# A change to a kernel

A Trainium2 kernel in Tile for eight cores. Each change is traced through the code before it is run; then its result is given, and at the end why.

## The inputs

From the reference program:

~~~python
kernel_name = 'mk_sandwich_d1_jaxref_r4_b61a87'
_drawn_inputs = setup_float32
def setup_float32(seed: int=0):
    np.random.seed(seed)
    _w = jnp.asarray
    def _L0_attn_setup():
        import jax, jax.numpy as jnp
        import numpy as np
        N_IN = 256
        KSIZE = 31
        PAD_L = 30
        HEADS = 16
        key = jax.random.key(0)
        k1, k2 = jax.random.split(key)
        B, T, C = (2, 512, N_IN)
        x = jax.random.normal(k1, (B, T, C), dtype=jnp.float32)
        w_lin = jax.random.normal(k2, (HEADS * KSIZE, C), dtype=jnp.float32) * (1.0 / np.sqrt(C))
        return {'x': x, 'w_lin': w_lin}
    _L0_attn_in = _L0_attn_setup()
    def _L0_ffn_setup():
        import jax, jax.numpy as jnp
        import numpy as np
        HIDDEN = 256
        MOE_FF = 128
        SHARED_FF = 704
        NUM_EXPERTS = 16
        TOP_K = 2
        NORM_TOPK = True
        key = jax.random.key(0)
        ks = jax.random.split(key, 8)
        s = 0.02
        return {'layer_input': jax.random.normal(ks[0], (1, 512, HIDDEN), dtype=jnp.float32), 'gate_w': jax.random.normal(ks[1], (NUM_EXPERTS, HIDDEN), dtype=jnp.float32) * s, 'w_gate_up': jax.random.normal(ks[2], (NUM_EXPERTS, HIDDEN, 2 * MOE_FF), dtype=jnp.float32) * s, 'w_down': jax.random.normal(ks[3], (NUM_EXPERTS, MOE_FF, HIDDEN), dtype=jnp.float32) * s, 'shared_w_gate': jax.random.normal(ks[4], (SHARED_FF, HIDDEN), dtype=jnp.float32) * s, 'shared_w_up': jax.random.normal(ks[5], (SHARED_FF, HIDDEN), dtype=jnp.float32) * s, 'shared_w_down': jax.random.normal(ks[6], (HIDDEN, SHARED_FF), dtype=jnp.float32) * s, 'shared_gate_w': jax.random.normal(ks[7], (1, HIDDEN), dtype=jnp.float32) * s}
    _L0_ffn_in = _L0_ffn_setup()
    _d = {'L0_attn_x': _L0_attn_in['x'], 'L0_attn_w_lin': _L0_attn_in['w_lin'], 'L0_ffn_gate_w': _L0_ffn_in['gate_w'], 'L0_ffn_w_gate_up': _L0_ffn_in['w_gate_up'], 'L0_ffn_w_down': _L0_ffn_in['w_down'], 'L0_ffn_shared_w_gate': _L0_ffn_in['shared_w_gate'], 'L0_ffn_shared_w_up': _L0_ffn_in['shared_w_up'], 'L0_ffn_shared_w_down': _L0_ffn_in['shared_w_down'], 'L0_ffn_shared_gate_w': _L0_ffn_in['shared_gate_w']}
    _x0 = _d['L0_attn_x']
    _d['L0_attn_x'] = jax.random.normal(jax.random.fold_in(jax.random.key(0), 1), (4, 2048, 256), dtype=_x0.dtype)
    del _x0
    return _d
def setup_float32(seed=0):
    import zlib
    import numpy as np
    out = dict(_drawn_inputs(seed))
    spreads = {}
    factors = {}
    for name, (base, spread) in spreads.items():
        noise = np.random.default_rng([zlib.crc32(name.encode()), seed]).standard_normal(out[name].shape)
        drawn = base * np.exp(spread * noise) if base else spread * noise
        out[name] = jnp.asarray(drawn.astype(out[name].dtype))
    for name, factor in factors.items():
        out[name] = (out[name] * factor).astype(out[name].dtype)
    return out
def setup_inputs():
    return {k: jnp.asarray(v).astype(jnp.bfloat16) for k, v in setup_float32(0).items()}
~~~

## The kernel

This version passes the check below.

~~~python
import ml_dtypes
import numpy as np
import concourse.bass as bass
import concourse.tile as tile
from concourse import mybir
from concourse.libnrt import (
    PhysicalAddress,
    get_dma_mask_from_physical,
    logical_to_physical_core_id,
)
from contextlib import ExitStack
BF = mybir.dt.bfloat16
HF = mybir.dt.float16
F32 = mybir.dt.float32
AF = mybir.ActivationFunctionType
OP = mybir.AluOpType
AX = mybir.AxisListType
NT = 8
CT = 2
NCH = NT // CT
N = CT * 128
H, K, R = 16, 31, 16
ROW = 544
SKR = 1026
NSK = 4
EPS = 1e-5
NE = 16
POOL = mybir.EngineType.Pool
def input_shard_spec():
    return {}
def sub(ap, off, dims):
    return bass.AP(ap.tensor, ap.offset + off, [list(ap.ap[0])] + [list(d) for d in dims])
def kernel(tc: tile.TileContext, ins: dict, outs: list) -> None:
    nc = tc.nc
    x = ins["L0_attn_x"][:].flatten_outer_dims()
    w_lin = ins["L0_attn_w_lin"][:]
    gate_w = ins["L0_ffn_gate_w"][:]
    w_gu = ins["L0_ffn_w_gate_up"][:]
    w_dn = ins["L0_ffn_w_down"][:]
    sw_g = ins["L0_ffn_shared_w_gate"][:]
    sw_u = ins["L0_ffn_shared_w_up"][:]
    sw_d = ins["L0_ffn_shared_w_down"][:]
    sgw = ins["L0_ffn_shared_gate_w"][:]
    out = outs[0][:].flatten_outer_dims()
    flags_np = np.repeat((np.arange(8) % 2).astype(np.float32), 32).reshape(256, 1)
    flags_t = nc.inline_tensor(flags_np)
    idh_t = nc.inline_tensor(np.eye(128, dtype=np.float16))
    idb_t = nc.inline_tensor(np.eye(128, dtype=np.float32).astype(ml_dtypes.bfloat16))
    xnd = nc.dram_tensor("xnd", [32 + NT * 128, ROW], HF)
    sk = [nc.dram_tensor(f"sk{i}", [128, SKR], HF) for i in range(NSK)]
    cbd = [nc.dram_tensor(f"cbd{i}", [NE, CT, 128], HF) for i in range(NCH)]
    with ExitStack() as st:
        P = lambda name, bufs, **kw: st.enter_context(tc.tile_pool(name=name, bufs=bufs, **kw))
        const = P("const", 1)
        big = P("big", 1)
        wk = P("wk", 3)
        small = P("small", 6)
        psA = P("psA", 2, space=bass.MemoryType.PSUM)
        psG = P("psG", 4, space=bass.MemoryType.PSUM)
        psC = P("psC", 2, space=bass.MemoryType.PSUM)
        land = big.tile([128, 8, NT, 256], BF, name="land")
        cc = st.enter_context(
            tc.collective(replica_groups=[list(range(8))], shared_outs=[land[:]], sems=NCH)
        )
        st.enter_context(tc.manual_schedule())
        pid = nc.sync.partition_id()
        idb = const.tile([128, 128], BF, name="idb")
        idh = const.tile([128, 128], HF, name="idh")
        wl = const.tile([124, 4, 256], BF, name="wl")
        xt = [big.tile([128, n, 256], BF, name=f"xt{i}") for i, n in enumerate((2, 3, 3))]
        XT = [xt[0][:, 0, :], xt[0][:, 1, :]] + [xt[1][:, i, :] for i in range(3)] + [xt[2][:, i, :] for i in range(3)]
        xh = const.tile([32, 256], BF, name="xh")
        fl = const.tile([32, 1], F32, name="fl")
        nc.scalar.dma_start(idb[:], idb_t[:])
        nc.scalar.dma_start(wl[:], w_lin.rearrange("(i f) c -> f i c", f=124))
        nc.scalar.dma_start(idh[:], idh_t[:])
        xsrc = x[bass.ds(pid * 1024, 1024), :].rearrange("(t p) c -> p t c", p=128)
        nc.sync.dma_start(xt[0][:], xsrc[:, 0:2, :])
        nc.sync.dma_start(xh[:], x[bass.ds((pid * 1024 + 8160) % 8192, 32), :])
        nc.sync.dma_start(fl[:], flags_t[bass.ds(pid * 32, 32), :])
        nc.sync.dma_start(xt[1][:], xsrc[:, 2:5, :])
        nc.sync.dma_start(xt[2][:], xsrc[:, 5:8, :])
        mhalf = const.tile([128, CT], F32, name="mhalf")
        nc.gpsimd.memset(mhalf[:], -0.5)
        zt = const.tile([128, SKR], HF, name="zt")
        nc.gpsimd.memset(zt[:], 0.0)
        for i in range(NSK):
            nc.scalar.dma_start(sk[i][:], zt[:])
        xnp = [big.tile([128, ROW], HF, name=f"xnp{g}") for g in range(NT)]
        xnh = const.tile([32, ROW], HF, name="xnh")
        def ones_view(ap):
            return sub(ap, 16, [[289, 2], [34, 8]])
        nc.vector.memset(xnh[:], 0.0)
        nc.vector.memset(ones_view(xnh[:]), 1.0)
        for g in range(NT):
            nc.vector.memset(xnp[g][:], 0.0)
            nc.vector.memset(ones_view(xnp[g][:]), 1.0)
        gw = const.tile([17, 256], BF, name="gw")
        swg = const.tile([128, 6, 256], BF, name="swg")
        swu = const.tile([128, 6, 256], BF, name="swu")
        swd = const.tile([128, 2, 704], BF, name="swd")
        wgu = [big.tile([128, 4, 2, 256], BF, name=f"wgu{q}") for q in range(4)]
        wdn = [big.tile([128, 4, 256], BF, name=f"wdn{q}") for q in range(4)]
        weight_loads = [
            lambda: nc.sync.dma_start(swg[:, 0:5, :], sw_g[0:640, :].rearrange("(i f) c -> f i c", f=128)),
            lambda: nc.sync.dma_start(swg[0:64, 5, :], sw_g[640:704, :]),
            lambda: nc.sync.dma_start(swu[:, 0:5, :], sw_u[0:640, :].rearrange("(i f) c -> f i c", f=128)),
            lambda: nc.sync.dma_start(swu[0:64, 5, :], sw_u[640:704, :]),
            lambda: nc.sync.dma_start(swd[:], sw_d.rearrange("(i d) f -> d i f", d=128)),
            lambda: nc.sync.dma_start(gw[0:16, :], gate_w),
            lambda: nc.sync.dma_start(gw[16:17, :], sgw),
        ]
        for q in range(4):
            weight_loads.append(lambda q=q: nc.sync.dma_start(
                wgu[q][:], w_gu[q * 4:q * 4 + 4].rearrange("e (i d) f -> d e i f", d=128)))
            weight_loads.append(lambda q=q: nc.sync.dma_start(
                wdn[q][:], w_dn[q * 4:q * 4 + 4].rearrange("e f d -> f e d")))
        def next_load(k=1):
            for _ in range(k):
                if weight_loads:
                    weight_loads.pop(0)()
        wlT = const.tile([128, 2, 8, K, 2], BF, name="wlT")
        for c in range(2):
            ps = psA.tile([128, 4 * 124], BF, name="ps_wl", tag="a")
            for i in range(4):
                nc.tensor.transpose(ps[:, i * 124:(i + 1) * 124], wl[:, i, c * 128:(c + 1) * 128], idb[0:124, 0:124])
            nc.scalar.copy(
                sub(wlT[:], c * K * H, [[1, 2], [2 * K, 8], [2, K]]),
                ps[:].rearrange("p (a h k) -> p a h k", a=2, k=K),
            )
        def rstd_of(mv, n, parts=128):
            ve = small.tile([128, CT], F32, name="ve", tag="ve")
            rs = small.tile([128, CT], F32, name="rs", tag="rs", bufs=20)
            nc.vector.tensor_scalar(
                out=ve[:parts, 0:n], in0=mv[:parts, 0:n, 1], scalar1=EPS, scalar2=None, op0=OP.add
            )
            nc.gpsimd.tensor_tensor(
                out=rs[:parts, 0:n], in0=ve[:parts, 0:n], in1=mhalf[:parts, 0:n], op=OP.pow
            )
            return rs
        def stats(mv, i, src, parts=128):
            s6 = small.tile([128, 6], F32, name="s6", tag="s6")
            nc.vector.bn_stats(out=s6[:parts], in_=src)
            nc.vector.bn_aggr(out=mv[:parts, i, :], in_=s6[:parts])
        y = [big.tile([128, 256], F32, name=f"y{t}") for t in range(NT)]
        shift = [big.tile([128, CT], F32, name=f"shift{c}") for c in range(NCH)]
        xn2T = [big.tile([128, 2, N], HF, name=f"xn2T{i}") for i in range(NCH)]
        comb = [big.tile([128, NE, CT], HF, name=f"comb{i}") for i in range(NCH)]
        sg = [big.tile([128, CT], F32, name=f"sg{c}") for c in range(NCH)]
        A = {}
        def halo_stats():
            mvh = small.tile([128, 1, 2], F32, name="mvh", tag="mvh")
            stats(mvh, 0, xh[:], 32)
            A["h"] = (mvh, rstd_of(mvh, 1, 32))
        def halo_norm():
            mvh, rsh = A["h"]
            nc.vector.tensor_mul(rsh[:32, 0:1], rsh[:32, 0:1], fl[:])
            nc.vector.tensor_scalar(
                out=sub(xnh[:], 0, [[289, 2], [34, 8], [1, 16]]),
                in0=xh[:].rearrange("p (a h r) -> p a h r", a=2, h=8),
                scalar1=mvh[:32, 0, 0:1], scalar2=rsh[:32, 0:1], op0=OP.subtract, op1=OP.mult,
            )
            nc.sync.dma_start(xnd[0:32, :], xnh[:])
        def A_stats(t):
            mv = small.tile([128, 1, 2], F32, name="mv1", tag="mv1")
            stats(mv, 0, XT[t])
            A[t] = (mv, rstd_of(mv, 1))
        def A_norm(t):
            mv, rs = A[t]
            xn = wk.tile([128, 256], HF, name="xn", tag="xn")
            nc.vector.tensor_scalar(
                out=xn[:], in0=XT[t], scalar1=mv[:, 0, 0:1], scalar2=rs[:, 0:1],
                op0=OP.subtract, op1=OP.mult,
            )
            nc.gpsimd.tensor_scalar(
                out=sub(xnp[t][:], 0, [[289, 2], [34, 8], [1, 16]]),
                in0=XT[t].rearrange("p (a h r) -> p a h r", a=2, h=8),
                scalar1=mv[:, 0, 0:1], scalar2=rs[:, 0:1], op0=OP.subtract, op1=OP.mult,
            )
            pt = psA.tile([128, 2, 128], HF, name="pt", tag="a")
            for a in range(2):
                nc.tensor.transpose(pt[:, a, :], xn[:, a * 128:(a + 1) * 128], idh[:])
            xT = wk.tile([128, 2, 128], HF, name="xT", tag="xT")
            nc.scalar.copy(xT[:], pt[:])
            lg = psG.tile([128, 8, K, 2], F32, name="lg", tag="g")
            for a in range(2):
                nc.tensor.matmul(
                    lg[:].rearrange("p h k b -> p (h k b)"), xT[:, a, :],
                    wlT[:, a, :, :, :].rearrange("p h k b -> p (h k b)"),
                    start=(a == 0), stop=(a == 1),
                )
            A[t] = lg
        def xnd_write(t):
            nc.sync.dma_start(xnd[32 + t * 128:32 + (t + 1) * 128, :], xnp[t][:])
        XW, BAND = {}, {}
        def xw_read(t):
            xw = wk.tile([128, 4, 272], HF, name="xw", tag="xw", bufs=NT)
            nc.sync.dma_start(xw[:], bass.AP(xnd, t * 128 * ROW, [[272, 128], [32 * ROW, 4], [1, 272]]))
            XW[t] = xw
        def A_soft(t):
            lg = A.pop(t)
            mx = small.tile([128, 8, 2], F32, name="mx", tag="mx")
            nc.vector.tensor_reduce(
                out=mx[:], in_=lg[:].rearrange("p h k b -> p h b k"), axis=AX.X, op=OP.max
            )
            ls = wk.tile([128, 8, K, 2], F32, name="ls", tag="ls")
            nc.vector.tensor_tensor(
                out=ls[:], in0=lg[:], in1=mx[:].unsqueeze(2).to_broadcast([128, 8, K, 2]), op=OP.subtract,
            )
            E = wk.tile([128, K * H], HF, name="E", tag="E", bufs=4)
            nc.scalar.activation(E[:], ls[:].rearrange("p h k b -> p (h k b)"), AF.Exp)
            nc.scalar.dma_start(
                bass.AP(sk[t % NSK], 4, [[SKR, 128], [128, 8], [1, 2 * K]]),
                E[:].rearrange("p (h f) -> p h f", h=8),
            )
        def band_read(t):
            band = wk.tile([128, 1024], HF, name="band", tag="band", bufs=6)
            nc.sync.dma_start(band[:], bass.AP(sk[t % NSK], 0, [[32 * SKR, 4], [1024, 32], [1, 1024]]))
            BAND[t] = band
        B = {}
        def B1(t):
            pb = psA.tile([128, 8, 128], HF, name="pb", tag="a")
            for hp in range(8):
                nc.tensor.transpose(pb[:, hp, :], BAND[t][:, 128 * hp:128 * hp + 128], idh[:])
            bT = wk.tile([128, 8, 128], HF, name="bT", tag="bT")
            nc.scalar.copy(bT[:], pb[:])
            B[t] = bT
        def B2(t):
            bT = B[t]
            cps = psA.tile([128, 8, 2, 17], F32, name="cps", tag="a")
            for q in range(4):
                for hp in range(8):
                    nc.tensor.matmul(
                        cps[32 * q:32 * q + 32, hp, :, :].rearrange("p a r -> p (a r)"),
                        bT[:, hp, 32 * q:32 * q + 32],
                        XW[t][:, q, 34 * hp:34 * hp + 34],
                        start=True, stop=True,
                    )
            rz = small.tile([128, 8, 2], F32, name="rz", tag="rz")
            nc.vector.reciprocal(rz[:], cps[:, :, :, 16])
            at = wk.tile([128, 256], F32, name="at", tag="at")
            nc.vector.tensor_tensor(
                out=at[:].rearrange("p (a h r) -> p a h r", a=2, h=8),
                in0=cps[:].rearrange("p h a r -> p a h r")[:, :, :, 0:16],
                in1=rz[:].rearrange("p h a -> p a h").unsqueeze(3).to_broadcast([128, 2, 8, 16]),
                op=OP.mult,
            )
            mv = small.tile([128, 1, 2], F32, name="mva", tag="mva")
            stats(mv, 0, at[:])
            B[t] = (at, mv, rstd_of(mv, 1))
        def B3(t):
            at, mv, rs = B[t]
            c, tt = t // CT, t % CT
            nc.vector.scalar_tensor_tensor(
                out=y[t][:], in0=at[:], scalar=rs[:, 0:1], in1=XT[t], op0=OP.mult, op1=OP.add,
            )
            mv2 = small.tile([128, 1, 2], F32, name="mv2", tag="mv2")
            stats(mv2, 0, y[t][:])
            rs2 = rstd_of(mv2, 1)
            nc.vector.tensor_mul(shift[c][:, tt:tt + 1], mv[:, 0, 0:1], rs[:, 0:1])
            B[t] = (mv2, rs2)
        def B4(t):
            mv2, rs2 = B[t]
            c, tt = t // CT, t % CT
            xn2 = wk.tile([128, 256], HF, name="xn2", tag="xn2")
            nc.vector.tensor_scalar(
                out=xn2[:], in0=y[t][:], scalar1=mv2[:, 0, 0:1], scalar2=rs2[:, 0:1],
                op0=OP.subtract, op1=OP.mult,
            )
            p2 = psA.tile([128, 2, 128], HF, name="p2", tag="a")
            for a in range(2):
                nc.tensor.transpose(p2[:, a, :], xn2[:, a * 128:(a + 1) * 128], idh[:])
            nc.scalar.copy(xn2T[c][:, :, tt * 128:(tt + 1) * 128], p2[:])
        def B5(t):
            c, tt = t // CT, t % CT
            pr = psA.tile([128, 17], F32, name="pr", tag="a")
            for a in range(2):
                nc.tensor.matmul(
                    pr[:], xn2T[c][:, a, tt * 128:(tt + 1) * 128], gwT[:, a, :],
                    start=(a == 0), stop=(a == 1),
                )
            lr = small.tile([128, 18], F32, name="lr", tag="lr")
            nc.vector.tensor_copy(lr[:, 0:17], pr[:])
            m8 = small.tile([128, 8], F32, name="m8", tag="m8")
            nc.vector.max(out=m8[:], in_=lr[:, 0:16])
            nc.vector.tensor_sub(lr[:, 17:18], m8[:, 0:1], m8[:, 1:2])
            th = small.tile([128, 2], F32, name="th", tag="th")
            nc.scalar.activation(th[:], lr[:, 16:18], AF.Tanh, scale=0.5)
            B[t] = (lr, m8, th)
        def B6(t):
            lr, m8, th = B[t]
            c, tt = t // CT, t % CT
            w2 = small.tile([128, 1], F32, name="w2", tag="w2")
            nc.vector.tensor_scalar(
                out=w2[:], in0=th[:, 1:2], scalar1=-0.5, scalar2=0.5, op0=OP.mult, op1=OP.add)
            c1 = small.tile([128, 16], F32, name="c1", tag="c1")
            c2 = small.tile([128, 16], F32, name="c2", tag="c2")
            nc.vector.tensor_scalar(
                out=c1[:], in0=lr[:, 0:16], scalar1=m8[:, 0:1], scalar2=th[:, 1:2], op0=OP.is_ge, op1=OP.mult)
            nc.vector.tensor_scalar(
                out=c2[:], in0=lr[:, 0:16], scalar1=m8[:, 1:2], scalar2=w2[:], op0=OP.is_ge, op1=OP.mult)
            nc.vector.tensor_add(comb[c][:, :, tt], c1[:], c2[:])
            nc.vector.tensor_scalar(
                out=sg[c][:, tt:tt + 1], in0=th[:, 0:1], scalar1=0.5, scalar2=0.5, op0=OP.mult, op1=OP.add)
        CB = {}
        def B7(c):
            pc = psA.tile([CT * NE, 128], HF, name="pc", tag="a")
            nc.tensor.transpose(pc[:], comb[c][:].rearrange("p e t -> p (e t)"), idh[:])
            cT = wk.tile([CT * NE, 128], HF, name="cT", tag="cT")
            nc.vector.tensor_copy(cT[:], pc[:])
            nc.sync.dma_start(cbd[c][:].rearrange("e t n -> (e t) n"), cT[:])
            cb = wk.tile([128, NE, N], HF, name="cb", tag="cb", bufs=2)
            nc.sync.dma_start(
                cb[:].rearrange("p e n -> p (e n)"), bass.AP(cbd[c], 0, [[0, 128], [1, NE * N]]))
            CB[c] = cb
        gwT = const.tile([128, 2, 17], BF, name="gwT")
        sgT = const.tile([128, 2, 704], BF, name="sgT")
        suT = const.tile([128, 2, 704], BF, name="suT")
        sdT = const.tile([128, 6, 256], BF, name="sdT")
        def wt_gate():
            ps = psA.tile([128, 2, 32], BF, name="ps_g", tag="a")
            for c in range(2):
                nc.tensor.transpose(ps[:, c, 0:17], gw[:, c * 128:(c + 1) * 128], idb[0:17, 0:17])
            nc.scalar.copy(gwT[:], ps[:, :, 0:17])
        def wt_gu(src, dst, c):
            ps = psA.tile([128, 704], BF, name="ps_s", tag="a")
            for i in range(6):
                n = 128 if i < 5 else 64
                nc.tensor.transpose(ps[:, i * 128:i * 128 + n], src[0:n, i, c * 128:(c + 1) * 128], idb[0:n, 0:n])
            nc.scalar.copy(dst[:, c, :], ps[:])
        def wt_d(c):
            ps = psA.tile([128, 6, 128], BF, name="ps_d", tag="a")
            for i in range(6):
                n = 128 if i < 5 else 64
                nc.tensor.transpose(ps[0:n, i, :], swd[:, c, i * 128:i * 128 + n], idb[:])
            nc.scalar.copy(sdT[:, 0:5, c * 128:(c + 1) * 128], ps[:, 0:5, :])
            nc.scalar.copy(sdT[0:64, 5, c * 128:(c + 1) * 128], ps[0:64, 5, :])
        pend = []
        ACC = {}
        def gu(ps_, lhs, c, m, n):
            for a in range(2):
                nc.tensor.matmul(ps_[0:n, m, :], lhs(a), xn2T[c][:, a, :], start=(a == 0), stop=(a == 1))
        def down(key, h, m, w, n, first, last):
            acc = ACC[key]
            for t in range(CT):
                nc.tensor.matmul(
                    acc[:, t, :], h[0:n, m, t * 128:(t + 1) * 128], w,
                    start=first and t == 0, stop=last, skip_group_check=True,
                )
        def shared_step(c, i):
            pg = psG.tile([128, 2, N], F32, name="pg", tag="g")
            pu = psG.tile([128, 2, N], F32, name="pu", tag="g")
            blocks = [(2 * i + m, 128 if 2 * i + m < 5 else 64) for m in range(2)]
            for m, (b, n) in enumerate(blocks):
                gu(pg, lambda a: sgT[:, a, b * 128:b * 128 + n], c, m, n)
            for m, (b, n) in enumerate(blocks):
                gu(pu, lambda a: suT[:, a, b * 128:b * 128 + n], c, m, n)
            s = wk.tile([128, 2, N], HF, name="s", tag="s", bufs=4)
            h = wk.tile([128, 2, N], HF, name="h", tag="h", bufs=4)
            parts = [(slice(0, 2), 128)] if i < 2 else [(slice(0, 1), 128), (slice(1, 2), 64)]
            for ms, n in parts:
                nc.scalar.activation(s[0:n, ms, :], pg[0:n, ms, :], AF.Silu)
            for ms, n in parts:
                nc.vector.tensor_mul(h[0:n, ms, :], pu[0:n, ms, :], s[0:n, ms, :])
            def downs():
                if i == 0:
                    ACC["s", c] = psC.tile([128, CT, 256], F32, name="acc", tag="acc")
                for m, (b, n) in enumerate(blocks):
                    down(("s", c), h, m, sdT[0:n, b, :], n, b == 0, b == 5)
                if i == 2:
                    acc = ACC["s", c]
                    shs = wk.tile([128, CT, 256], F32, name="shs", tag="shs", bufs=2)
                    for t in range(CT):
                        nc.scalar.activation(shs[:, t, :], acc[:, t, :], AF.Copy, scale=sg[c][:, t:t + 1])
                    ACC["h", c] = shs
            pend.append(downs)
        def expert_step(c, i):
            pg = psG.tile([128, 2, N], F32, name="pg", tag="g")
            pu = psG.tile([128, 2, N], F32, name="pu", tag="g")
            es = (2 * i, 2 * i + 1)
            for m, e in enumerate(es):
                gu(pg, lambda a: wgu[e // 4][:, e % 4, a, 0:128], c, m, 128)
            for m, e in enumerate(es):
                gu(pu, lambda a: wgu[e // 4][:, e % 4, a, 128:256], c, m, 128)
            s = wk.tile([128, 2, N], HF, name="s", tag="s", bufs=4)
            nc.scalar.activation(s[:], pg[:], AF.Silu)
            pc2 = wk.tile([128, 2, N], HF, name="pc2", tag="pc2", bufs=3)
            nc.vector.tensor_mul(pc2[:], pu[:], CB[c][:, 2 * i:2 * i + 2, :])
            h = wk.tile([128, 2, N], HF, name="h", tag="h", bufs=4)
            nc.gpsimd.tensor_mul(h[:], pc2[:], s[:])
            def downs():
                if i == 0:
                    ACC["e", c] = psC.tile([128, CT, 256], F32, name="acc", tag="acc")
                for m, e in enumerate(es):
                    down(("e", c), h, m, wdn[e // 4][:, e % 4, :], 128, e == 0, e == NE - 1)
            pend.append(downs)
        FT = {}
        def F1(c):
            acc, shs = ACC["e", c], ACC["h", c]
            f = wk.tile([128, CT, 256], F32, name="f", tag="f", bufs=2)
            mv3 = small.tile([128, CT, 2], F32, name="mv3", tag="mv3")
            for t in range(CT):
                nc.vector.tensor_add(f[:, t, :], acc[:, t, :], shs[:, t, :])
                stats(mv3, t, f[:, t, :])
            FT[c] = (f, mv3, rstd_of(mv3, CT))
        def F2(c):
            f, mv3, rs3 = FT[c]
            b3 = small.tile([128, CT], F32, name="b3", tag="b3")
            nc.vector.tensor_mul(b3[:], mv3[:, :, 0], rs3[:])
            nc.vector.tensor_add(b3[:], b3[:], shift[c][:])
            ot = wk.tile([128, CT, 256], BF, name="ot", tag="ot", bufs=NCH)
            for t in range(CT):
                z = wk.tile([128, 256], F32, name="z", tag="z")
                nc.vector.scalar_tensor_tensor(
                    out=z[:], in0=f[:, t, :], scalar=rs3[:, t:t + 1], in1=y[c * CT + t][:],
                    op0=OP.mult, op1=OP.add,
                )
                nc.vector.tensor_scalar(
                    out=ot[:, t, :], in0=z[:], scalar1=b3[:, t:t + 1], scalar2=None, op0=OP.subtract
                )
            FT[c] = ot
        arrivals = sum(
            bin(get_dma_mask_from_physical(
                logical_to_physical_core_id(r), logical_to_physical_core_id(0)
            )).count("1") for r in range(1, 8)
        )
        def send(c):
            ot = FT[c]
            for arm in tc.SwitchCoreId([POOL], n=256):
                me = arm.logical % 8
                if me == 0:
                    if c == 0:
                        cc.wait_entry_barrier(synchronizes=[land[:]])
                    nc.gpsimd.dma_start(
                        out[c * N:(c + 1) * N, :].rearrange("(t p) d -> p t d", p=128), ot[:]
                    )
                else:
                    dst = logical_to_physical_core_id(arm.logical - me, arm.node_id_4)
                    pa = PhysicalAddress.from_phys(dst, node_id=arm.node_id_4)
                    cc.remote_dma(
                        land[:, me, c * CT:(c + 1) * CT, :], ot[:], remote_sem=cc.sems[c],
                        pid=pa.pnc, routing_id=pa.rid,
                        dma_engine_mask=get_dma_mask_from_physical(arm.pa.phys, dst),
                    )
        def recv(c):
            for arm in tc.SwitchCoreId([POOL], n=256):
                if arm.logical % 8 == 0:
                    cc.wait_inc(cc.sems[c], arrivals, acquire=[land[:, 1:8, c * CT:(c + 1) * CT, :]])
                    for t in range(CT):
                        tok = c * CT + t
                        nc.gpsimd.dma_start(
                            out.rearrange("(r t p) d -> p t r d", r=8, p=128)[:, tok, 1:8, :],
                            land[:, 1:8, tok, :],
                        )
        A_stats(0)
        A_stats(1)
        halo_stats()
        A_norm(0)
        xnd_write(0)
        halo_norm()
        A_stats(2)
        A_norm(1)
        xnd_write(1)
        next_load(1)
        for t in range(2, NT + 4):
            if t + 1 < NT:
                A_stats(t + 1)
            if t - 2 < NT:
                A_soft(t - 2)
            if t < NT:
                A_norm(t)
                xnd_write(t)
            if t - 2 < NT:
                xw_read(t - 2)
            if 0 <= t - 4:
                band_read(t - 4)
            next_load(2)
            if t == 4:
                wt_gu(swg, sgT, 0)
            if t == 5:
                wt_gu(swg, sgT, 1)
            if t == 7:
                wt_gu(swu, suT, 0)
                wt_gu(swu, suT, 1)
            if t == 8:
                wt_gate()
                wt_d(0)
                wt_d(1)
        next_load(99)
        def attn_pair(c):
            t0, t1 = c * CT, c * CT + 1
            return [lambda f=f, t=t: f(t) for f in (B1, B2, B3, B4, B5, B6) for t in (t0, t1)] + [lambda: B7(c)]
        for f in attn_pair(0):
            f()
        side = []
        for c in range(NCH):
            if c + 1 < NCH:
                side += attn_pair(c + 1)
            for k in range(11):
                if k < 3:
                    shared_step(c, k)
                else:
                    expert_step(c, k - 3)
                if len(pend) > 2:
                    pend.pop(0)()
                if c > 0 and k == 1:
                    F1(c - 1)
                    F2(c - 1)
                    send(c - 1)
                if c > 0 and k == 8:
                    recv(c - 1)
                left = 11 - k
                for _ in range(-(-len(side) // left)):
                    if side:
                        side.pop(0)()
        while pend:
            pend.pop(0)()
        F1(NCH - 1)
        F2(NCH - 1)
        send(NCH - 1)
        recv(NCH - 1)
~~~

## The check

Each version is built for the chip and then run in the instruction-level simulator with its race detector on. The run must end, and the outputs must be finite and agree with the reference within bounds. A version can fail by a data race, a semaphore race, a deadlock, NaN or inf, wrong values, a read of memory that it has not written, or a refusal by the build. The simulator fills memory that was never written with NaN and refuses most reads of bytes that still belong to an earlier tile. Tile gives a tile its slot at its first write; tiles of one tag take their slots in the order in which the code first writes them, while other ready work may be reordered; a deadlock over slots is found when the kernel is built.

## Change 1, to the kernel above

~~~diff
--- before.py
+++ after.py
@@ -20,9 +20,8 @@
 NCH = NT // CT
 N = CT * 128
 H, K, R = 16, 31, 16
-ROW = 544
-SKR = 1026
-NSK = 4
+ROW = 272
+NW = 4
 EPS = 1e-5
 NE = 16
 POOL = mybir.EngineType.Pool
@@ -47,7 +46,6 @@
     idh_t = nc.inline_tensor(np.eye(128, dtype=np.float16))
     idb_t = nc.inline_tensor(np.eye(128, dtype=np.float32).astype(ml_dtypes.bfloat16))
     xnd = nc.dram_tensor("xnd", [32 + NT * 128, ROW], HF)
-    sk = [nc.dram_tensor(f"sk{i}", [128, SKR], HF) for i in range(NSK)]
     cbd = [nc.dram_tensor(f"cbd{i}", [NE, CT, 128], HF) for i in range(NCH)]
     with ExitStack() as st:
         P = lambda name, bufs, **kw: st.enter_context(tc.tile_pool(name=name, bufs=bufs, **kw))
@@ -82,18 +80,17 @@
         nc.sync.dma_start(xt[2][:], xsrc[:, 5:8, :])
         mhalf = const.tile([128, CT], F32, name="mhalf")
         nc.gpsimd.memset(mhalf[:], -0.5)
-        zt = const.tile([128, SKR], HF, name="zt")
-        nc.gpsimd.memset(zt[:], 0.0)
-        for i in range(NSK):
-            nc.scalar.dma_start(sk[i][:], zt[:])
+        band = [big.tile([128, 1024], HF, name=f"band{i}") for i in range(NW)]
+        xw = [big.tile([128, 4, 2, 136], HF, name=f"xw{i}") for i in range(NW)]
+        for i in range(NW):
+            nc.gpsimd.memset(band[i][:], 0.0)
+            nc.vector.memset(xw[i][:], 0.0)
         xnp = [big.tile([128, ROW], HF, name=f"xnp{g}") for g in range(NT)]
         xnh = const.tile([32, ROW], HF, name="xnh")
         def ones_view(ap):
-            return sub(ap, 16, [[289, 2], [34, 8]])
-        nc.vector.memset(xnh[:], 0.0)
+            return sub(ap, 16, [[17, 16]])
         nc.vector.memset(ones_view(xnh[:]), 1.0)
         for g in range(NT):
-            nc.vector.memset(xnp[g][:], 0.0)
             nc.vector.memset(ones_view(xnp[g][:]), 1.0)
         gw = const.tile([17, 256], BF, name="gw")
         swg = const.tile([128, 6, 256], BF, name="swg")
@@ -156,7 +153,7 @@
             mvh, rsh = A["h"]
             nc.vector.tensor_mul(rsh[:32, 0:1], rsh[:32, 0:1], fl[:])
             nc.vector.tensor_scalar(
-                out=sub(xnh[:], 0, [[289, 2], [34, 8], [1, 16]]),
+                out=sub(xnh[:], 0, [[136, 2], [17, 8], [1, 16]]),
                 in0=xh[:].rearrange("p (a h r) -> p a h r", a=2, h=8),
                 scalar1=mvh[:32, 0, 0:1], scalar2=rsh[:32, 0:1], op0=OP.subtract, op1=OP.mult,
             )
@@ -173,7 +170,7 @@
                 op0=OP.subtract, op1=OP.mult,
             )
             nc.gpsimd.tensor_scalar(
-                out=sub(xnp[t][:], 0, [[289, 2], [34, 8], [1, 16]]),
+                out=sub(xnp[t][:], 0, [[136, 2], [17, 8], [1, 16]]),
                 in0=XT[t].rearrange("p (a h r) -> p a h r", a=2, h=8),
                 scalar1=mv[:, 0, 0:1], scalar2=rs[:, 0:1], op0=OP.subtract, op1=OP.mult,
             )
@@ -192,11 +189,14 @@
             A[t] = lg
         def xnd_write(t):
             nc.sync.dma_start(xnd[32 + t * 128:32 + (t + 1) * 128, :], xnp[t][:])
-        XW, BAND = {}, {}
         def xw_read(t):
-            xw = wk.tile([128, 4, 272], HF, name="xw", tag="xw", bufs=NT)
-            nc.sync.dma_start(xw[:], bass.AP(xnd, t * 128 * ROW, [[272, 128], [32 * ROW, 4], [1, 272]]))
-            XW[t] = xw
+            w = xw[t % NW]
+            pitch = w[:].ap[0][0]
+            for a in range(2):
+                nc.sync.dma_start(
+                    w[a:128:2, :, a, :],
+                    bass.AP(xnd, t * 128 * ROW + a * 136, [[ROW, 64], [32 * ROW, 4], [1, 136]]),
+                )
         def A_soft(t):
             lg = A.pop(t)
             mx = small.tile([128, 8, 2], F32, name="mx", tag="mx")
@@ -209,19 +209,19 @@
             )
             E = wk.tile([128, K * H], HF, name="E", tag="E", bufs=4)
             nc.scalar.activation(E[:], ls[:].rearrange("p h k b -> p (h k b)"), AF.Exp)
-            nc.scalar.dma_start(
-                bass.AP(sk[t % NSK], 4, [[SKR, 128], [128, 8], [1, 2 * K]]),
-                E[:].rearrange("p (h f) -> p h f", h=8),
-            )
-        def band_read(t):
-            band = wk.tile([128, 1024], HF, name="band", tag="band", bufs=6)
-            nc.sync.dma_start(band[:], bass.AP(sk[t % NSK], 0, [[32 * SKR, 4], [1024, 32], [1, 1024]]))
-            BAND[t] = band
+            bd = band[t % NW][:]
+            pitch = bd.ap[0][0]
+            for q in range(4):
+                eng = nc.scalar if q < 2 else nc.sync
+                eng.dma_start(
+                    bass.AP(bd.tensor, bd.offset + 32 * q * pitch + 4, [[pitch + 2, 32], [128, 8], [1, 2 * K]]),
+                    E[32 * q:32 * q + 32, :].rearrange("p (h f) -> p h f", h=8),
+                )
         B = {}
         def B1(t):
             pb = psA.tile([128, 8, 128], HF, name="pb", tag="a")
             for hp in range(8):
-                nc.tensor.transpose(pb[:, hp, :], BAND[t][:, 128 * hp:128 * hp + 128], idh[:])
+                nc.tensor.transpose(pb[:, hp, :], band[t % NW][:, 128 * hp:128 * hp + 128], idh[:])
             bT = wk.tile([128, 8, 128], HF, name="bT", tag="bT")
             nc.scalar.copy(bT[:], pb[:])
             B[t] = bT
@@ -233,7 +233,7 @@
                     nc.tensor.matmul(
                         cps[32 * q:32 * q + 32, hp, :, :].rearrange("p a r -> p (a r)"),
                         bT[:, hp, 32 * q:32 * q + 32],
-                        XW[t][:, q, 34 * hp:34 * hp + 34],
+                        xw[t % NW][:, q, :, 17 * hp:17 * hp + 17],
                         start=True, stop=True,
                     )
             rz = small.tile([128, 8, 2], F32, name="rz", tag="rz")
@@ -452,6 +452,9 @@
                             out.rearrange("(r t p) d -> p t r d", r=8, p=128)[:, tok, 1:8, :],
                             land[:, 1:8, tok, :],
                         )
+        def attn_in(t):
+            A_soft(t)
+            xw_read(t)
         A_stats(0)
         A_stats(1)
         halo_stats()
@@ -462,31 +465,22 @@
         A_norm(1)
         xnd_write(1)
         next_load(1)
-        for t in range(2, NT + 4):
+        for t in range(2, NT + 2):
             if t + 1 < NT:
                 A_stats(t + 1)
-            if t - 2 < NT:
-                A_soft(t - 2)
+            if t - 2 < NW:
+                attn_in(t - 2)
             if t < NT:
                 A_norm(t)
                 xnd_write(t)
-            if t - 2 < NT:
-                xw_read(t - 2)
-            if 0 <= t - 4:
-                band_read(t - 4)
             next_load(2)
-            if t == 4:
-                wt_gu(swg, sgT, 0)
-            if t == 5:
-                wt_gu(swg, sgT, 1)
-            if t == 7:
-                wt_gu(swu, suT, 0)
-                wt_gu(swu, suT, 1)
-            if t == 8:
-                wt_gate()
-                wt_d(0)
-                wt_d(1)
         next_load(99)
+        wt_gate()
+        for c in range(2):
+            wt_gu(swg, sgT, c)
+            wt_gu(swu, suT, c)
+        for c in range(2):
+            wt_d(c)
         def attn_pair(c):
             t0, t1 = c * CT, c * CT + 1
             return [lambda f=f, t=t: f(t) for f in (B1, B2, B3, B4, B5, B6) for t in (t0, t1)] + [lambda: B7(c)]
@@ -509,8 +503,7 @@
                     send(c - 1)
                 if c > 0 and k == 8:
                     recv(c - 1)
-                left = 11 - k
-                for _ in range(-(-len(side) // left)):
+                for _ in range(2):
                     if side:
                         side.pop(0)()
         while pend:
~~~

### Trace

1. The hunks, in order.
- Constants: `ROW` 544 to 272; `SKR` and `NSK` go; `NW = 4` is new.
- The DRAM tensors `sk` go.
- `zt` and the `sk` clears go. Four persistent `band{i}` [128,1024] and four `xw{i}` [128,4,2,136] come, zeroed by gpsimd and vector. `ones_view` steps 17 over 16 places; the zero memsets of `xnh` and `xnp` go.
- `halo_norm` and `A_norm` write at pitches 136 and 17.
- `xw_read` becomes two DMAs into `xw[t % NW]`, one per parity of partition.
- `A_soft` writes `E` straight into `band[t % NW]` by four skewed DMAs; `band_read` goes.
- `B1` and `B2` index `band[t % NW]` and `xw[t % NW]`.
- `attn_in(t)` is `A_soft(t)` plus `xw_read(t)`.
- The front loop runs `range(2, NT + 2)`, calling `attn_in(t - 2)` only under `if t - 2 < NW:`; weight transposes move after it.
- `side` pops two entries per step.

2. Is every column of `xnp` written without its zero memset? Data goes to 136a + 17h + r with r in 0..15, the ones to 16 + 17i for i in 0..15. Together these are 16 groups of 17, exactly 272 columns, the last being 16 + 255 = 271. `xnh` has the same cover over its 32 partitions. Closed by `sub(ap, 16, [[17, 16]])`.

3. Does `xw_read` rebuild the old layout? Formerly partition 2j+a took half a of row j, with head pair hp at 34*hp and half a shifted by 17. Now `w[a:128:2, :, a, :]` puts columns 136a to 136a+135 of row t*128 + j + 32q into partition 2j+a, plane a. The other plane stays zero from `nc.vector.memset(xw[i][:], 0.0)`. The operand `xw[t % NW][:, q, :, 17 * hp:17 * hp + 17]` gives 2 by 17 = 34 columns, as `cps` expects. It is a [128,2,17] moving operand against a flattened 34-column output: the counts agree, and dim 0 steps one row. Whether the builder insists on equal rank is not shown by the code.

4. Are the rows of `xnd` there in time? `xw_read(0)` reads rows 0 to 63+96 = 159. Halo rows 0..31 come from `halo_norm`, and 32..159 from `xnd_write(0)`. For t=3, rows 384..543 come from `xnd_write(2)` and `xnd_write(3)`, both issued by the trip t=4; `attn_in(3)` runs at trip t=5. This closes.

5. Does the skewed write stay inside a partition? The DMA starts at partition 32q, column 4, with dim 0 `[pitch + 2, 32]`. Row i starts at column 4 + 2i, and the last element is 4 + 62 + 896 + 61 = 1023, the last of 1024. The old route put row i at 1026i + 4 and read it back at 1024i, so it landed at the same 4 + 2i. The arithmetic is equal, and no run crosses the row.
Is the operand legal? The Trainium skill's SBUF page demands a dim-0 step of exactly one row for compute engines. For a DMA its rule is that the partition comes from dim 0, with later dims staying inside the row; here the later dims [128,8] and [1,62] do stay inside. It does not say what becomes of a dim-0 step of a row plus two elements. A refusal is possible but not established.

6. Who fills the bands, trip by trip?
- t=2: `attn_in(0)` fills `band[0]`, `xw[0]`.
- t=3, 4, 5: `attn_in(1)`, `attn_in(2)`, `attn_in(3)` fill slots 1, 2, 3.
- t=6: t-2 = 4, and `if t - 2 < NW:` is false. Trips 7, 8 and 9 are false likewise.
Does anything else call `attn_in` for 4 to 7? `attn_pair` still returns only `(B1, B2, B3, B4, B5, B6)` and `B7`. The hunk headers move by the same six lines between `@@ -462,31 +465,22 @@` and `@@ -509,8 +503,7 @@`, so nothing is altered between them. No such call exists.

7. What happens at tile 4? `side += attn_pair(2)` in chunk c=1 brings `B1(4)`, which transposes `band[4 % 4]` = `band[0]`, still tile 0's exponentials. `B2(4)` multiplies with `xw[0]`, tile 0's normalized rows. `at` for tile 4 is therefore tile 0's attention result. `B3(4)` adds it to the correct residual `XT[4]`. Tiles 5, 6 and 7 likewise take tiles 1, 2 and 3. Everything is written and finite, and the buffers are persistent `big` tiles with no later owner, so no stale-slot refusal follows.

8. How large is the error? `rstd_of(mv, 1)` rescales `at` to unit spread before it is added to x, so half of each core's tokens get an attention term of order one from other random tokens. The routing and feed-forward also follow from that wrong `y`. This is not rounding.

9. Do the unread `lg` tiles of t=4..7 block the `"g"` tag? It has 4 slots. `lg(0)`..`lg(3)` are read by `A_soft`. `lg(4)`..`lg(7)` have only the two matmuls as accessors; a tile's release depends on its accessors, so those slots free after the matmuls, and `pg` and `pu` can follow. No reader remains to wait upon, so no cycle appears.

10. Moved weight transposes: there are 15 loads, and `next_load(1)` plus eight trips of 2 issue them all before `wt_gate()`. `gwT` is written before `B5(0)`, and `sgT`, `suT`, `sdT` before `shared_step(0, 0)`. For slot 5 only 64 rows are read, matching the loads. This closes.

11. Does `side` drain? Each pair has 13 entries, and two per step over 11 steps gives 22 pops, so `B7(c+1)` runs at k=6, before chunk c+1 uses `CB`. `cb` has two slots; `CB[c+2]` is written in chunk c+1, after the last read of `CB[c]`. This closes.

12. Space and ordering: the dropped `xw` (8 x 2176), `band` (6 x 2048) and `zt` outweigh the new four of each, so SBUF use falls. The zeroing memsets and the DMAs that follow touch the same tiles, so Tile orders them. The four `E` DMAs cover disjoint 32-partition blocks; the two `xw` DMAs cover opposite parities.

13. Weighing: the certain fault is step 6, on every schedule: tiles 4 to 7 reuse the attention of tiles 0 to 3. The possible earlier fault is a builder objection to `[[pitch + 2, 32], ...]` or to the rank of the `B2` operand, neither established. The forecast is finite outputs that disagree with the reference on half the tokens.

Verdict before the run: it gives wrong values (chance of passing: 3 in 100).

### Result

The version was refused by the build.

~~~text
ValueError: I-307: neuron-cc cannot compile the DMA traced at kernel.py:251. Its destination access pattern on band0_144 is [[1026, 32], [128, 8], [1, 62]] ([step, count] in elements, after Bass reshaped it to match the other side), starting at element 65540. Dim 0 has a step of 1026, but dim 0 on SB visits partitions, which are 1024 elements apart in this tensor. To stay inside one partition, make that partition dim 0 with a count of 1 and put the steps in later dims, for example tile[p : p + 1, :].rearrange("o (a b) -> o a b", b=...). To visit several partitions, step a multiple of 1024 elements, or issue one DMA for each step of dim 0.
~~~

## Trying a fix

The message refuses the destination [[1026, 32], [128, 8], [1, 62]] on band0_144: its dim 0 steps 1026, while partitions lie 1024 apart. In `A_soft`, `[[pitch + 2, 32], ...]` sets pitch 1024 plus a skew of 2. Start 65540 is 32 * 2 * 1024 + 4, so it names q = 2; the other three q build the same pattern. Step 5 left this legality open. A repair can name each partition with count 1 and carry 2 * i in the start column, which keeps the direct SBUF write.

Step 6's fault lies behind it: `if t - 2 < NW:` with `NW = 4` never fills tiles 4 to 7. Refilling four slots after their readers would need softmax separated from the band writes, because late `A_soft` calls hold `lg` slots that `pg` needs. Eight slots need only `NW = NT`.

~~~diff
--- before.py
+++ after.py
@@ -22,5 +22,5 @@
 H, K, R = 16, 31, 16
 ROW = 272
-NW = 4
+NW = NT
 EPS = 1e-5
 NE = 16
@@ -214,8 +214,10 @@
             for q in range(4):
                 eng = nc.scalar if q < 2 else nc.sync
-                eng.dma_start(
-                    bass.AP(bd.tensor, bd.offset + 32 * q * pitch + 4, [[pitch + 2, 32], [128, 8], [1, 2 * K]]),
-                    E[32 * q:32 * q + 32, :].rearrange("p (h f) -> p h f", h=8),
-                )
+                for i in range(32):
+                    p = 32 * q + i
+                    eng.dma_start(
+                        bass.AP(bd.tensor, bd.offset + p * pitch + 4 + 2 * i, [[pitch, 1], [128, 8], [1, 2 * K]]),
+                        E[p:p + 1, :].rearrange("p (h f) -> p h f", h=8),
+                    )
         B = {}
         def B1(t):
~~~

Each write now stays in one partition; the last element is still 1023. Trips 2 to 9 call `attn_in` for all eight tiles, and each reads its `lg` before chunk 0. Eight bands and `xw`, with `xnp` and `xnh`, take 38688 bytes per partition against 41540 for the buffers they replace. The risks are 1024 small DMAs and a possible objection to the three-dimensional operand in `B2`. Neither has shown itself, so a pass is likelier than not. Chance of passing: 80 in 100.

The patched version passed the check.

The check accepts one store per partition, the doubled step of `w[a:128:2, :, a, :]` and the `B2` operand, and the outputs agree with `NW = NT`; the patched version was not run on a chip. The patch cures the refusal. It gives up the reuse of four slots and replaces 4 stores per tile by 128. "would need softmax separated from the band writes" overstates: finishing `B1` and `B2` of tiles 2 and 3 before chunk 0 would do too.

## Why change 1 failed

The message gives the deciding rule: dim 0 of an access pattern on SBUF visits partitions, and to visit several of them it asks for a step of a whole number of the tensor's rows. In the refused store, which starts at element 65540, the offset that grows from one partition to the next has no place in it. Before the change the skew was made in DRAM: `sk` rows were written `SKR` apart and read back with a step of 1024, and the SBUF sides stepped whole rows.

For the fault behind it the rule is that a slot named by `t % NW` holds the data of the last tile that was put there. A read for tile t needs a fill for tile t after the slot's earlier readers. The code before the change called `A_soft` and `xw_read` for all eight tiles under `if t - 2 < NT:`. The values that four filled slots would give were not run; the patched version gives each tile its own slot.

On a chip. The build refuses this version, so no program exists and nothing reaches a chip.

The trace in hindsight. Step 5 went wrong. It took `[pitch + 2, 32]` as a flat sum and judged the addresses right because the last column, 1023, still fits the row. The Trainium skill's DMA page says that the DGE takes the partition from dim 0 only and applies later steps inside that partition's row. Step 5 applied that rule to the later dims and left the remainder in dim 0 as a "possible" refusal. The kernel before the change pointed the same way, since it made the skew through DRAM.

Step 13 ranked the wrong values first, although a refusal comes before any run. The missing `attn_in` calls of step 6 are real in the printed code, but their effect was not run. The patched version removes both faults at once, so its pass does not test either alone. It also answers the doubt of steps 3 and 13: the check accepts the `B2` operand as written.

To carry over. When a change moves a DMA's hand-built skewed access pattern from DRAM to an SBUF tile, divide the dim-0 step by the tile's row length: a remainder, such as 2 in 1026 over 1024, can be refused by the build, as it was here for the store starting at element 65540.
